# A change to a kernel

A Trainium2 kernel in raw Bass. Each change is traced through the code before it is run; then its result is given, and at the end why.

## The inputs

From the reference program:

~~~python
kernel_name = 'mk_gnn_preln_d4_gnn_r8_0593c1'
~~~

The reference program's inputs, by name, type and shape:

~~~text
x: float32 [6250, 128]
src: int32 [106250]
dst: int32 [106250]
edge_attr_128: float32 [106250, 128]
node_type_3: int32 [6250]
L0_gnn_global_context: float32 [64]
L0_gnn_Wk: float32 [3, 128, 128]
L0_gnn_Wq: float32 [3, 128, 128]
L0_gnn_Wv: float32 [3, 128, 128]
L0_gnn_rel_att: float32 [8, 16, 16]
L0_gnn_rel_msg: float32 [8, 16, 16]
L0_gnn_rel_pri: float32 [8]
L0_gnn_Wa: float32 [3, 128, 128]
L0_gnn_skip: float32 [3]
L0_gnn_ln_g: float32 [128]
L0_gnn_ln_b: float32 [128]
L0_gnn_film_w: float32 [64, 256]
L0_gnn_film_b: float32 [256]
L2_gnn_W_root: float32 [128, 128]
L2_gnn_b_root: float32 [128]
L2_gnn_W_msg: float32 [128, 128]
L2_gnn_W_src: float32 [128, 128]
L2_gnn_W_dst: float32 [128, 128]
L2_gnn_W_edge: float32 [128, 128]
L3_gnn_W_l: float32 [128, 128]
L3_gnn_b_l: float32 [128]
L3_gnn_W_r: float32 [128, 128]
L3_gnn_gamma: float32 [128]
L3_gnn_beta: float32 [128]
~~~

## The kernel

This version passes the check below. Parts that the changes do not touch are left out, as marked.

~~~python
import numpy as np
import concourse.bass as bass
from concourse import mybir
from contextlib import ExitStack
F32 = mybir.dt.float32
BF16 = mybir.dt.bfloat16
I32 = mybir.dt.int32
ALU = mybir.AluOpType
ACT = mybir.ActivationFunctionType
AX = mybir.AxisListType
P = 128
D = 128
HEADS = 8
DH = D // HEADS
TYPES = 3
CTX = 64
EPS = 1e-5
ALIGN = 4
QUAD = 4
RING = 4
DEEP = 8
UNROLL = 8
BEHIND = 3
PIECE = 5
EARLY = 2
GROUP = 16
NEG = -1e30
PAD_NODE = 1 << 20
# ... lines 29 to 49 left out
def wait(eng, sem, value):
    if isinstance(value, int) and value <= 0:
        return
    eng.wait_ge(sem, value)
def build(nc, sz, a):
    NB, NS, T = sz.blocks, sz.slots, sz.tiles
    NQ, PARTS = sz.quads, sz.parts
    LIVE = sz.live
    ctx = ExitStack()
    with ctx:
        def sb(name, shape, dt=F32):
            return ctx.enter_context(nc.sbuf_tensor(name, shape, dt))
        def sem(name):
            return ctx.enter_context(nc.semaphore(name))
        def dram(name, shape, dt=F32):
            return nc.dram_tensor(name, shape, dt, kind="Internal").ap()
# ... lines 66 to 73 left out
        X = sb("X", [P, NS, D])
        H = sb("H", [P, NS, D])
        QTR = sb("QTR", [P, NS * D])
        accw = NS * (D + HEADS + 1)
        fw = sz.span + 2
        ACCR = sb("ACCR", [P, max(NS * 2 * D, accw + 3 * sz.span)])
        FLG = sb("FLG", [P, max(PARTS * fw // 2, 2 * QUAD * 2 * D + T + 2 * P, 3 * T)])
        MV = sb("MV", [P, RING, QUAD, D])
        G = sb("G", [P, RING * QUAD * 2 * D])
        SCR = sb("SCR", [P, 3072])
        S = sb("S", [P, RING, QUAD, P])
        ST = sb("ST", [P, 2, QUAD, P])
        REL = sb("REL", [P, T])
        SRC = sb("SRC", [P, T], I32)
        BROW = sb("BROW", [1, T], I32)
        W = sb("W", [P, TYPES * 3 * D])
        ROWS = sb("ROWS", [P, 5, D])
        ident = sb("ident", [P, P])
        iota = sb("iota", [P, P])
        MASK = sb("MASK", [P, NS, TYPES])
        ALPHA = sb("ALPHA", [P, NS])
        DEG = sb("DEG", [P, NS])
        OUTDEG = sb("OUTDEG", [P, NS])
# ... lines 97 to 99 left out
        LASTK = sb("LASTK", [1, 8], I32)
        QT = QTR[:, 0:NS * D].rearrange("p (b d) -> p b d", d=D)
        acc0 = ACCR[:, 0:accw].rearrange("p (b d) -> p b d", d=D + HEADS + 1)
        acc1 = ACCR[:, 0:NS * D].rearrange("p (b d) -> p b d", d=D)
        acc2 = ACCR[:, 0:NS * 2 * D].rearrange("p (b d) -> p b d", d=2 * D)
        acc3 = acc2[:, :, 0:D]
        STATS = ACCR[:, 0:NS * 6].rearrange("p (b k) -> p b k", k=6)
        AT = ACCR[:, accw:accw + 2 * sz.span].rearrange("p (r g e) -> p r g e", r=2, e=P)
        FMAX = ACCR[:, accw + 2 * sz.span:accw + 3 * sz.span]
        flags = FLG[:, 0:PARTS * fw // 2].bitcast(BF16).rearrange("p (m j) -> p m j", m=PARTS)
        SROW = FLG[0:1, 2 * QUAD * 2 * D:2 * QUAD * 2 * D + T].bitcast(I32)
        TURNS = FLG[0:1, 2 * QUAD * 2 * D + T:2 * QUAD * 2 * D + T + 2 * P].bitcast(I32)
        RHS = FLG[:, 0:2 * QUAD * 2 * D].rearrange("p (r j d) -> p r j d", r=2, j=QUAD)
        G2 = G[:, :].rearrange("p (r j d) -> p r j d", r=RING, j=QUAD)
        G1 = G[:, :].rearrange("p (r j d) -> p r j d", r=DEEP, j=QUAD)
        PSA = ctx.enter_context(nc.psum_tensor("PSA", [P, 2, QUAD, 2 * D], F32))
        PB = [ctx.enter_context(nc.psum_tensor(f"PB{i}", [P, 512], F32)) for i in range(4)]
        PSQ = PSA[:, :, :, :].rearrange("p r j d -> p (r j d)").rearrange("p (r j d) -> p r j d", r=BEHIND + 1, j=QUAD)
        QD = [PB[1 + r][:, :].rearrange("p (j d) -> p j d", j=QUAD) for r in range(2)]
        HOP = PB[3][:, 3 * P:4 * P]
        IOTAP = PB[0][:, 0:P]
        GATEP = PB[3][:, :].rearrange("p (j d) -> p j d", j=QUAD)
        dve_done = sem("dve_done")
        consts = sem("consts")
        def edge_sems(n):
            s = {"onehot_ready": sem(f"onehot_ready_{n}")}
            if n != "scores":
                s |= {k: sem(f"{k}_{n}") for k in ("agg_done", "rows_added")}
            if n != "messages":
                s["gathered"] = [sem(f"gathered{r}_{n}") for r in range(DEEP if n in ("degree", "mean") else RING)]
            return s
        block = ctx.enter_context(nc.Block())
        reg_note = "computed on the chip from the tile's position, always in range"
        def at(i, u, d, ring=RING):
            v = u + d
            i = i + v // UNROLL if v // UNROLL else i
            v %= UNROLL
            return i * UNROLL + v, v % ring, i * (UNROLL // ring) + v // ring, v
        def valid(q):
            return not isinstance(q, int) or 0 <= q < NQ
        def live(q):
            return not isinstance(q, int) or 0 <= q < LIVE
        def position(k):
            m, k = divmod(k, GROUP * sz.chunk)
            g, t = divmod(k, GROUP)
            return m * GROUP * sz.chunk + t * sz.chunk + g
        def gathered_by(q, slot, turn):
            if not isinstance(q, int):
                return (turn + 1) * QUAD * 16
            return 16 * sum(position(k) < LIVE * QUAD for n in range(slot, q + 1, RING) for k in range(n * QUAD, n * QUAD + QUAD))
        def steps(eng, fn, trailing, lead=1):
            for i in range(lead):
                for u in range(UNROLL):
                    fn(i, u)
            if sz.iters > lead + 1:
                with eng.Fori(lead, sz.iters - 1) as i:
                    for u in range(UNROLL):
                        fn(i, u)
            for u in range(UNROLL):
                fn(sz.iters - 1, u)
            for u in range(trailing):
                fn(sz.iters, u)
        LAG = sz.part_iters + 1
# ... lines 163 to 183 left out
        def pairs(eng, fn, trailing):
            n = NS // 2
            for r in range(4):
                fn(r, r % 2)
            if n > 3:
                with eng.Fori(2, n - 1) as i:
                    for r in range(2):
                        fn(i * 2 + r, r)
            for r in range(2):
                fn(NS - 2 + r, r)
            for r in range(trailing):
                fn(NS + r, r)
        TURNS_ALL = sz.turns
        per_iter = UNROLL // QUAD
        def turn_at(i, u, d):
            v = u - d
            i = i + v // UNROLL if v // UNROLL else i
            v %= UNROLL
            if v % QUAD != 1:
                return None
            t, r = i * per_iter + v // QUAD, (v // QUAD) % 2
            return (t, r) if not isinstance(t, int) or 0 <= t < TURNS_ALL else None
        def tiles_by(t, more):
            return min(t * GROUP + more, LIVE * QUAD) if isinstance(t, int) else t * GROUP + more
        def after(d):
            return QUAD * (TURNS_ALL - 1) + 2 + d - NQ
        HIST_STEPS = LIVE // 2
        OUT_KNOWN = HIST_STEPS + BEHIND
        FIRST = max(2 * TURNS_ALL, OUT_KNOWN + 1 + OUT_KNOWN % 2)
        def early_turn(i, u, d, hist):
            v = u - d - FIRST
            if hist or v % 2:
                return None
            t, r = i * (UNROLL // 2) + v // 2, v // 2 % 2
            return (t, r) if not isinstance(t, int) or 0 <= t < TURNS_ALL else None
        def early_steps(eng, fn, last):
            calm = HIST_STEPS // UNROLL
            first = FIRST // UNROLL + 3
            for i in range(2):
                for u in range(UNROLL):
                    fn(i, u, True)
            with eng.Fori(2, calm) as i:
                for u in range(UNROLL):
                    fn(i, u, True)
            for i in range(calm, first):
                for u in range(UNROLL):
                    fn(i, u, i * UNROLL + u < HIST_STEPS)
            with eng.Fori(first, sz.iters - 1) as i:
                for u in range(UNROLL):
                    fn(i, u, False)
            for v in range((sz.iters - 1) * UNROLL, FIRST + 2 * (TURNS_ALL - 1) + last + 1):
                fn(v // UNROLL, v % UNROLL, False)
        def group_of(i, u, d):
            v = u + d
            i = i + v // UNROLL if v // UNROLL else i
            return i * (UNROLL * QUAD // GROUP) + (v % UNROLL) // QUAD
        def CLINE(k):
            return W[0:1, TYPES * D + k * P:TYPES * D + (k + 1) * P]
        def has_block(b):
            return not isinstance(b, int) or 0 <= b < NS
        class Chain:
            def __init__(self, eng, s):
                self.eng, self.sem, self.n = eng, s, 0
            def __call__(self, ins):
                ins.then_inc(self.sem, 1)
                self.n += 1
                self.eng.wait_ge(self.sem, self.n)
        def bc(ap, shape, dim):
            return ap.unsqueeze(dim).to_broadcast(shape)
# ... lines 253 to 261 left out
        KEYS_KNOWN, WINDOWS_KNOWN, TURNS_KNOWN, SIG_IN, FILM_IN, TILES_MASKED, FILM_KNOWN = range(1, 8)
        TOTALS, ORDER_KNOWN, W_COMBINED, TILES_TURNED = range(1, 5)
        turns_in = sem("turns_in")
        tiles_stored = sem("tiles_stored")
        flags_in = sem("flags_in")
        acc_cleared = sem("acc_cleared")
        pool_added = sem("pool_added")
        reordered = sem("reordered")
# ... lines 270 to 291 left out
        NE = NB + 1
        SHIFT = ALIGN.bit_length() - 1
        STORES = 16 * (6 + sz.chunk)
        flag_dmas = HEADS * (PARTS + 1) + 1
        NC = sz.cols
        WK = 3 * D
        TC = -(-sz.edges // P)
        DSTI = G[:, 0:TC].bitcast(I32)
        DSTF = G[:, T:T + TC]
        DSTK = G[:, T:2 * T]
        SRCW = G[:, 2 * T:3 * T].bitcast(I32).rearrange("p (c e) -> p c e", c=NC)
        DSTW = G[:, 3 * T:3 * T + NC * (P + 1)].bitcast(I32).rearrange("p (c e) -> p c e", c=NC)
        SRCF = SCR[:, 0:T].rearrange("p (c e) -> p c e", c=NC)
        RELF = SCR[:, T:2 * T].rearrange("p (c e) -> p c e", c=NC)
        JUNK = SCR[:, 2 * T:2 * T + TC]
        JUNKA = G[:, 2 * T:2 * T + TC]
        VAL = SCR[:, 2 * T:3 * T].rearrange("p (c e) -> p c e", c=NC)
        STARTS = SCR[:, 2 * T:2 * T + T // 2].bitcast(BF16).rearrange("p (c e) -> p c e", c=NC)
        DKF = DSTK.rearrange("p (c e) -> p c e", c=NC)
        KEYW = G[:, 0:T].rearrange("p (c e) -> p c e", c=NC)
        RELB = G[:, T:T + T // 2].bitcast(BF16).rearrange("p (c e) -> p c e", c=NC)
        q0 = [0]
        def cut(n, dt=F32):
            v = QTR[:, q0[0]:q0[0] + n]
            q0[0] += n
            return v if dt == F32 else v.bitcast(dt)
        ON_ACT = NS * 3 // 5
# ... lines 319 to 331 left out
        M = cut(NC * NE).rearrange("p (c b) -> p c b", c=NC)
        MD = cut(NC * NE).rearrange("p (c b) -> p c b", c=NC)
        thrI = cut(NE, I32)
        iotaI = cut(P, I32)
        NTI = cut(NS, I32)
        RELROW0 = S[:, 0:2, :, :].rearrange("p r j e -> p (r j e)").bitcast(BF16).rearrange("p (r e) -> p r e", r=RING)
        SKIP = cut(4)
        SIG = cut(4)
        PRI8 = cut(HEADS)
        KEYS = cut(3 * NB).rearrange("p (k b) -> p k b", k=3)
        DIAG = cut(3 * NB).rearrange("p (k b) -> p k b", k=3)
        PICK = cut(3 * NB).rearrange("p (k b) -> p k b", k=3)
        SORTED = cut(3 * NB).rearrange("p (k b) -> p k b", k=3)
# ... lines 345 to 349 left out
        SF = S[:, :, :, :].rearrange("p r j e -> p (r j e)")
        WKT = SF[:, 0:384].rearrange("p (t d) -> p t d", t=3)
        WVT = SF[:, 384:768].rearrange("p (t d) -> p t d", t=3)
        ATTB, MSGB = SF[:, 768:896], SF[:, 896:1024]
        FILMW = SF[0:CTX, 1024:1280]
        CTXB = SF[0:CTX, 1280:1408]
        CTXC = SF[0:CTX, 1408:1409]
        W3 = W[:, :].rearrange("p (t c) -> p t c", t=TYPES)
        WA = W[:, 0:TYPES * D].rearrange("p (t c) -> p t c", t=TYPES)
        PRI = ROWS[:, 0, :]
        PRJ = G[:, 2048:4096]
        MB = PRJ[:, 0:2 * WK].rearrange("p (r t d) -> p r t d", r=2, t=3)
        HT = PRJ[:, 2 * WK:4 * WK].rearrange("p (r t d) -> p r t d", r=2, t=3)
        STG = PRJ[:, 4 * WK:4 * WK + 4 * D].rearrange("p (r d) -> p r d", r=2)
        def proj_sems(n):
            s = {k: sem(f"{k}_{n}") for k in ("placed", "turned", "copied", "multiplied", "evacuated", "inputs")}
            if n == "typed_qkv":
                s["stored"] = [sem(f"stored{r}_{n}") for r in range(2)]
            return s
# ... lines 369 to 392 left out
        def act_proj(act, n):
            s, (ni, w, cols) = proj[n], proj_w[n]
            def step(b, r):
                act.wait_ge(s["turned"], b + 1)
                wait(act, s["multiplied"], b - 1)
                nc.scalar.copy(HT[:, r, 0:ni, :].rearrange("p t d -> p (t d)"),
                               PB[r][:, 0:ni * P]).then_inc(s["copied"], 1)
            pairs(act, step, 0)
        def dve_proj(dve, n):
            s = proj[n]
            dve.sem_inc(s["inputs"], 1)
            def copy(dst, src):
                return nc.vector.tensor_scalar(dst, src, 1.0, None, ALU.mult)
            def step(b, r):
                if has_block(b):
                    wait(dve, s["turned"], b - 1)
                if has_block(b):
                    src = H if n == 0 else acc0
                    nc.vector.tensor_tensor(
                        MB[:, r, :, :], src[:, bass.ds(b, 1), 0:D].to_broadcast([P, 3, D]),
# ... lines 413 to 432 left out
        def sp_proj(sp, n):
            s = proj[n]
            def step(b, r):
                sp.wait_ge(s["evacuated"], b + 1)
                sp.dma_start(tab2[bass.ds(b * P, P), :], STG[:, r, :]).then_inc(s["stored"][r], 16)
            pairs(sp, step, 0)
# ... lines 439 to 454 left out
        sage = {k: sem(k + "_sage") for k in ("mean_put", "own_put", "sage_turned", "sage_copied", "sage_multiplied", "dve_step", "spread_out",
                                              "rows_normed", "gelu_out", "rows_final")}
        may_go = sem("may_go")
        MIX_STEPS = 4
        GATE_STEPS, GATE_USED, GATE_SPREAD, GATE_FACTORS = 9, 4, 7, 9
        SAGE_STEPS, SAGE_BIASED, SAGE_SPREAD, SAGE_FACTORS, SAGE_SCALED = 7, 1, 3, 5, 7
        rows_read = {0: scored["multiplied"], 2: ps[2]["agg_done"], 3: gated["multiplied"], 4: ps[4]["agg_done"]}
        PROD = SCR[:, 0:1024].rearrange("p (r j d) -> p r j d", r=2, j=QUAD)
        ABUF = SCR[:, 1024:1280].rearrange("p (r c) -> p r c", r=2)
        WMW = D + HEADS + 1
        WM = SCR[:, 1280:1280 + 2 * QUAD * WMW].rearrange("p (r j d) -> p r j d", r=2, j=QUAD)
        AE = SCR[:, 2400:2656].rearrange("p (r c) -> p r c", r=2)
        ATS = SCR[:, 2656:2912].rearrange("p (r e) -> p r e", r=2)
        LOH = SCR[:, 0:2048].bitcast(BF16).rearrange("p (r j c) -> p r j c", r=2 * RING, j=QUAD)
        HIH = SCR[:, 2048:2048 + RING * QUAD * NS].bitcast(BF16).rearrange("p (r j c) -> p r j c", r=2 * RING, j=QUAD)
        HN = SCR[:, 0:2 * D].rearrange("p (r d) -> p r d", r=2)
        HNT = SCR[:, 2 * D:4 * D].rearrange("p (r d) -> p r d", r=2)
        MIXED = SCR[:, 4 * D:8 * D].rearrange("p (r d) -> p r d", r=2)
        HC = LIVE * QUAD
        LO = FLG[:, 0:HC // 2].bitcast(BF16)
        HI = FLG[:, HC // 2:HC].bitcast(BF16)
        SRCPM = FLG[:, HC:2 * HC].bitcast(I32)
        SRCTMP = FLG[:, 2 * HC:3 * HC].bitcast(I32)
        RELROW = SCR[:, 0:512].bitcast(BF16).rearrange("p (r e) -> p r e", r=2)
        FAR = SCR[:, 512:1024]
        EA = SCR[:, 1024:3072].rearrange("p (r j e) -> p r j e", r=RING, j=QUAD)
        MEANS = SCR[:, 0:4 * D].rearrange("p (r k d) -> p r k d", r=2, k=2)
        TURNED = SCR[:, 4 * D:8 * D].rearrange("p (r k d) -> p r k d", r=2, k=2)
        YB = SCR[:, 8 * D:10 * D].rearrange("p (r d) -> p r d", r=2)
        eps_col, minus_p = small[:, 14:15], small[:, 15:16]
        TS = MASK[:, :, :].rearrange("p b t -> p (b t)")[:, 0:32].rearrange("p (r k) -> p r k", r=2)
        ATP = PB[3][:, 0:P]
        AEP = PB[3][:, P:2 * P]
        HISTP = PB[2][:, 0:NS]
        def registers(eng, row, q, most):
            _, values = nc.values_load_multi_w_load_instructions(
                row[0:1, bass.ds(q * QUAD, QUAD)], engines=[eng.engine], min_val=0, max_val=most,
                skip_runtime_bounds_check_because=reg_note)
            return values
        def turn_block(eng, t, row=0):
            return nc.values_load(TURNS[0:1, bass.ds(row * P + t, 1)], engines=[eng.engine], min_val=0, max_val=NB if row == 0 else NB - 2,
                                  skip_runtime_bounds_check_because=reg_note)
        def line_of(tab, b):
            return tab[:, bass.ds(b, 1), :].rearrange("p o d -> p (o d)")
        def in_order(k):
            m, k = divmod(k, GROUP * sz.chunk)
            t, g = divmod(k, sz.chunk)
            return m * GROUP * sz.chunk + g * GROUP + t
        def ordered(v):
            return v.rearrange("o (m g t) -> o m t g", m=PARTS, t=GROUP)
        def pool_gathers(pool, n, rows, table):
            s = ps[n]
            ring = len(s["gathered"])
            for q in range(NQ if n == 0 else LIVE):
                slot, turn = q % ring, q // ring
                if turn:
                    pool.wait_ge(rows_read[n], q - ring + 1)
                    if n == 0:
                        pool.wait_ge(mv_stored[slot], turn * 16)
                    pool.sem_inc(may_go, 1)
                for j in range(QUAD):
                    k = q * QUAD + j if n == 0 else in_order(q * QUAD + j)
                    if n == 0 and position(k) >= LIVE * QUAD:
                        continue
                    nc.gpsimd.indirect_dma_start(
                        out=rows[:, slot, j, :], out_offset=None, in_=table,
                        in_offset=bass.IndirectOffsetOnAxis(ap=SRC[:, k:k + 1], axis=0),
                    ).then_inc(s["gathered"][slot], 16)
        @block.gpsimd
        def _(pool):
            nc.gpsimd.memset(ident[:, :], 0.0).then_inc(consts, 1)
            pool.wait_ge(consts, 1)
            nc.gpsimd.affine_select(out=ident[:, :], in_=ident[:, :], compare_op=ALU.not_equal, fill=1.0,
                                    base=0, pattern=[[-1, P]], channel_multiplier=1)
            nc.gpsimd.iota(iotaI, pattern=[[1, P]], base=0, channel_multiplier=0)
            nc.gpsimd.iota(thrI, pattern=[[P, NE]], base=0, channel_multiplier=0)
            nc.gpsimd.iota(pI, pattern=[[0, 1]], base=0, channel_multiplier=1)
            nc.gpsimd.iota(cI, pattern=[[8, NC]], base=0, channel_multiplier=0).then_inc(c_ready, 1)
            pool.wait_ge(planned, WINDOWS_KNOWN)
            pool.sem_inc(may_go, 1)
            for c in range(NC):
                for src, dst in ((a["src_win"], SRCW), (a["dst_win"], DSTW)):
                    nc.gpsimd.indirect_dma_start(
                        out=dst[:, c, :], out_offset=None, in_=src,
                        in_offset=bass.IndirectOffsetOnAxis(ap=wI[:, c:c + 1], axis=0)).then_inc(windows_in, 16)
            node, steps_done = [P, NS, D], [0]
            def each(out, x, y, op):
                nc.gpsimd.tensor_tensor(out, x, y, op).then_inc(pool_added, 1)
                steps_done[0] += 1
                pool.wait_ge(pool_added, steps_done[0])
            pool.wait_ge(planned, FILM_KNOWN)
            for b in range(0, NS, PIECE):
                some = slice(b, b + PIECE)
                piece = [P, PIECE, D]
                each(acc1[:, some, :], H[:, some, :], bc(ROWS[:, 3, :], piece, 1), ALU.mult)
                each(acc1[:, some, :], acc1[:, some, :], bc(ROWS[:, 2, :], piece, 1), ALU.add)
                each(X[:, some, :], X[:, some, :], acc1[:, some, :], ALU.add)
            pool.wait_ge(tiles_stored, STORES)
            starts = flagd.rearrange("(m g t) e -> t m g e", m=PARTS, t=GROUP)
            with nc.allow_non_contiguous_dma(reason="single flags"):
                for h in range(HEADS):
                    for m in range(PARTS):
                        nc.gpsimd.dma_start(flags[h:P:HEADS, m, 0:sz.span].rearrange("t (g e) -> t g e", e=P),
                                            starts[:, m]).then_inc(flags_in, 16)
                    nc.gpsimd.dma_start(flags[h:P - HEADS:HEADS, :, sz.span:sz.span + 1], starts[1:GROUP, :, 0, 0:1]).then_inc(flags_in, 16)
                run = sz.chunk * GROUP
                if PARTS > 1:
                    nc.gpsimd.dma_start(LASTK[0:1, 1:PARTS], metad[2:3, run - 1:(PARTS - 1) * run:run]).then_inc(flags_in, 16)
            nc.gpsimd.memset(acc0, 0.0).then_inc(acc_cleared, 1)
            for r in range(2):
                pool.wait_ge(proj[0]["stored"][r], 16 * NS // 2)
            pool_gathers(pool, 0, G2, tab2)
            pool.wait_ge(ps[1]["rows_added"], T)
            nc.gpsimd.tensor_copy(SCR[:, 0:T].rearrange("p (m t g) -> p m t g", m=PARTS, t=GROUP), ordered(REL[:, :])).then_inc(reordered, 1)
            pool.wait_ge(reordered, 1)
            nc.gpsimd.tensor_copy(REL[:, :], SCR[:, 0:T]).then_inc(reordered, 1)
            pool.wait_ge(table_out, 16)
            pool_gathers(pool, 2, G1, tab1)
            pool.wait_ge(mixed_out, 16 * TURNS_ALL)
            pool_gathers(pool, 3, G2, tab2)
            pool.wait_ge(rows_stored, 16 * TURNS_ALL)
            pool_gathers(pool, 4, G1, tab1)
        def sp_mixed(sp):
            def store(t, r):
                sp.wait_ge(mixed["staged"], t + 1)
                sp.sem_inc(may_go, 1)
                wait(sp, mixed_out, t * 16)
                sp.sem_inc(may_go, 1)
                b = turn_block(sp, t)
                sp.dma_start(tab2[bass.ds(b * P, P), :], MIXED[:, r, :]).then_inc(mixed_out, 16)
# ... lines 585 to 591 left out
        def sp_edge_rows(sp):
            def step(i, u):
                q, slot, turn, v = at(i, u, 0)
                if live(q):
                    wait(sp, gated["pre_done"], q - RING + 1)
                    sp.sem_inc(may_go, 1)
                    wait(sp, gated["far_known"], q - 1)
                    sp.sem_inc(may_go, 1)
                    sp.dma_start(RELROW[:, v % 2, :], reld.rearrange("(q r) e -> q (r e)", r=QUAD)[bass.ds(q, 1), :]
                                 .to_broadcast([P, QUAD * P])).then_inc(rel_loaded[v % 2], 16)
# ... lines 602 to 610 left out
        def sp_results(sp):
            def store(t):
                sp.wait_ge(sage["rows_final"], t + 1)
                sp.sem_inc(may_go, 1)
                wait(sp, out_stored, t * 16)
                sp.sem_inc(may_go, 1)
                b = turn_block(sp, t, 1)
                sp.dma_start(a["out"][bass.ds(b * P, P), :], line_of(X, b)).then_inc(out_stored, 16)
            store(0)
            with sp.Fori(1, TURNS_ALL) as t:
                store(t)
        def sp_layer0(sp):
            s = ps[0]
            def row(q, slot):
                wait(sp, scored["st_made"], q - RING + 1)
                sp.sem_inc(may_go, 1)
                sp.dma_start(RELROW0[:, slot, :], relt.rearrange("(q r) e -> q (r e)", r=QUAD)[bass.ds(q, 1), :]
                             .to_broadcast([P, QUAD * P])).then_inc(row_loaded[slot], 16)
            def step(i, u, scores, messages):
# ... lines 630 to 633 left out
                if messages and valid(q):
                    sp.wait_ge(mv_stored[slot], (turn + 1) * 16)
                    sp.sem_inc(may_go, 1)
                    wait(sp, weighted["weighted"], q - RING + 1)
                    sp.sem_inc(may_go, 1)
                    sp.dma_start(MV[:, slot, :, :].rearrange("p j d -> p (j d)"),
                                 mvd[bass.ds(q, 1), :, :].rearrange("o p f -> (o p) f")).then_inc(mv_loaded[slot], 16)
                q, slot, turn, _ = at(i, u, 0)
                if scores and valid(q):
                    sp.wait_ge(s["gathered"][slot], gathered_by(q, slot, turn))
                    sp.sem_inc(may_go, 1)
                    sp.dma_start(mvd[bass.ds(q, 1), :, :].rearrange("o p (j d) -> (o p) j d", j=QUAD),
                                 G2[:, slot, :, D:2 * D]).then_inc(mv_stored[slot], 16)
# ... lines 647 to 649 left out
        def row_bc(v, n):
            return v.rearrange("(o n) -> o n", o=1).to_broadcast([P, n])
# ... lines 652 to 716 left out
        def pe_agg(pe, n, q, slot, par, rhs, width, banks=None, depth=2):
            s = ps[n]
            pe.wait_ge(s["onehot_ready"], q + 1)
            wait(pe, s["rows_added"], (q + 1 - depth) * QUAD)
            for j in range(QUAD):
                last = nc.tensor.matmul((PSA if banks is None else banks)[:, par, j, 0:width], S[:, slot, j, :], rhs(j), start=True, stop=True)
            last.then_inc(s["agg_done"], 1)
# ... lines 724 to 740 left out
        def pe_plain(pe, n):
            s = ps[n]
            def step(i, u):
                q, slot, turn, v = at(i, u, 0)
                if n == 4:
                    pe_sage(pe, i, u)
                if not live(q):
                    return
                _, deep, round_, _ = at(i, u, 0, DEEP)
                pe.wait_ge(s["gathered"][deep], (round_ + 1) * 64)
                pe_agg(pe, n, q, slot, slot, lambda j: G1[:, deep, j, :], D, PSQ, BEHIND + 1)
            steps(pe, step, after(3) if n == 4 else 0, 2)
# ... lines 753 to 812 left out
            def hop(lhs, rhs, dst):
                hops[0] += 1
                pe.wait_ge(hop_in, hops[0])
                nc.tensor.matmul(dst, lhs, rhs, start=True, stop=True).then_inc(hop_out, 1)
            def carries(m):
                pe.wait_ge(s["grp_copied"], min((m + 1) * sz.chunk + 1, sz.groups))
                wait(pe, w["grp_copied"], m * sz.chunk)
                for _ in range(2):
                    for _ in range(2):
                        hop(small[:, 0:1], ident[:, :], HOP[0:1, :])
                    hop(CLINE(3), small[0:1, 3:4], HOP[:, 0:1])
                if m:
                    hop(small[:, 0:1], ident[:, :], HOP[0:1, :])
                pe.wait_ge(exp_in, m + 1)
# ... lines 827 to 895 left out
        def _(act):
            turn_no = [0]
            roots = [0]
            def root(t):
                roots[0] += 1
                act.wait_ge(root_in, roots[0])
                nc.scalar.activation(t[:, :], t[:, :], ACT.Sqrt).then_inc(root_out, 1)
            def normalise(src, dst, func):
                root(st2)
                turn_no[0] += 1
                act.wait_ge(factors_known, turn_no[0])
                for b in range(ON_ACT):
                    nc.scalar.activation(dst[:, b, :], src[:, b, :], func, bias=st1[:, b:b + 1],
                                         scale=st2[:, b:b + 1]).then_inc(normed, 1)
            def turn_root(s, i, u, d, every, nth):
                now = turn_at(i, u, d)
                if now:
                    t, r = now
                    act.wait_ge(s["dve_step"], t * every + nth)
                    nc.scalar.activation(TS[:, r, 8:9], TS[:, r, 7:8], ACT.Sqrt, bias=eps_col).then_inc(s["spread_out"], 1)
            def act_degree(act):
                t_ = mixed
                def step(i, u, hist):
                    now = early_turn(i, u, 5, hist)
                    if now:
                        t, r = now
                        act.wait_ge(t_["multiplied"], t + 1)
                        act.sem_inc(may_go, 1)
                        if not isinstance(t, int) or t >= 2:
                            act.wait_ge(mixed_out, (t - 1) * 16)
                            act.sem_inc(may_go, 1)
                        nc.scalar.copy(line_of(QT, turn_block(act, t)), PB[2 + r][:, 2 * D:3 * D])
                        nc.scalar.copy(MIXED[:, r, :], PB[2 + r][:, 0:2 * D]).then_inc(t_["staged"], 1)
# ... lines 929 to 935 left out
                    if now:
                        t, r = now
                        act.wait_ge(t_["factors"], t * 2 + 2)
                        act.sem_inc(may_go, 1)
                        if not isinstance(t, int) or t >= 2:
                            act.wait_ge(t_["multiplied"], t - 1)
                            act.sem_inc(may_go, 1)
                        nc.scalar.activation(HN[:, r, :], line_of(X, turn_block(act, t)), ACT.Relu, bias=TS[:, r, 9:10],
                                             scale=TS[:, r, 8:9]).then_inc(t_["rows_normed"], 1)
                    now = early_turn(i, u, 0, hist)
                    if now:
                        t, r = now
                        act.wait_ge(t_["dve_step"], t * MIX_STEPS + MIX_STEPS)
                        nc.scalar.activation(TS[:, r, 8:9], TS[:, r, 7:8], ACT.Sqrt, bias=eps_col).then_inc(t_["spread_out"], 1)
                    if isinstance(i, int) and i * UNROLL + u == OUT_KNOWN:
                        root(OUTDEG)
                early_steps(act, step, 5)
            act.wait_ge(counted, 1)
            def count(b):
                nc.scalar.activation(JUNKA, DSTF, ACT.Sign, bias=thr_half[:, bass.ds(b, 1)], scale=-1.0,
                                     accum_out=cnt[:, bass.ds(b, 1)]).then_inc(counted_too, 1)
            count(half)
            with act.Fori(half + 1, NE) as b:
                act.wait_ge(counted_too, b - half)
                count(b)
            act.wait_ge(planned, SIG_IN)
            nc.scalar.activation(SIG[:, 0:3], SKIP[:, 0:3], ACT.Sigmoid).then_inc(sig_out, 1)
            normalise(X, H, ACT.Relu)
            act_proj(act, 0)
            s, w = scored, weighted
            def exponentials(m):
                act.wait_ge(exp_in, m + 1)
                nc.scalar.activation(AT[:, m % 2, :, :], FMAX.rearrange("p (g e) -> p g e", e=P), ACT.Exp).then_inc(exp_out, 1)
                act.wait_ge(exp_out, m + 1)
                if m:
                    act.wait_ge(scale_in, m)
                    nc.scalar.activation(CLINE(4)[:, 24:24 + HEADS], CLINE(4)[:, 16:16 + HEADS], ACT.Exp).then_inc(scale_out, 1)
            def ring_group(g):
                flat = AT.rearrange("p r g e -> p (r g e)")
                return flat[:, bass.ds((g % (2 * sz.chunk)) * P, P)]
            def step(i, u, scores, messages):
                q, slot, turn, v = at(i - LAG, u, -1)
                if messages and valid(q) and v % 4 == 0:
                    act.wait_ge(w["grp_turned"], group_of(i - LAG, u, -1) + 1)
                    wait(act, w["weighted"], q - QUAD)
                    nc.scalar.copy(AE[:, (v // 4) % 2, :], AEP).then_inc(w["grp_copied"], 1)
                q, slot, turn, v = at(i - LAG, u, -2)
                if messages and valid(q):
                    wait(act, ps[1]["agg_done"], q - 1)
                    wait(act, w["grp_copied"], group_of(i - LAG, u, -2) + 1)
# ... lines 986 to 1015 left out
            def spread_rows(q, turn, v):
                act.wait_ge(rel_loaded[v % 2], (turn + 1) * 16)
                nc.scalar.activation(FAR, RELROW[:, v % 2, :], ACT.Square, bias=minus_p).then_inc(s["far_known"], 1)
                wait(act, s["pre_done"], q - 1)
                act.wait_ge(s["far_known"], q + 1)
                nc.scalar.activation(ST[:, v % 2, :, :].rearrange("p j e -> p (j e)"), FAR, ACT.Relu, bias=1.0, scale=-1.0
                                     ).then_inc(s["st_made"], 1)
            def step(i, u):
# ... lines 1024 to 1036 left out
                if now:
                    t, r = now
                    act.wait_ge(settled["dve_step"], t * GATE_STEPS + GATE_FACTORS)
                    wait(act, rows_stored, t * 16)
                    act.sem_inc(may_go, 1)
                    b = turn_block(act, t)
                    nc.scalar.activation(line_of(H, b), line_of(X, b), ACT.Relu, bias=TS[:, r, 9:10],
# ... lines 1044 to 1048 left out
            def step(i, u):
# ... lines 1050 to 1068 left out
                if now:
                    t, r = now
                    wait(act, s["sage_turned"], t - 1)
                    act.sem_inc(may_go, 1)
                    nc.scalar.copy(MEANS[:, r, 1, :], line_of(H, turn_block(act, t))).then_inc(s["own_put"], 1)
            steps(act, step, after(6), 2)
        def plain(dve, n, onehot, row_adder, more=None, trailing=BEHIND):
            def step(i, u):
                q, slot, turn, v = at(i, u, -BEHIND)
                add = row_adder(n, acc3, D, q, slot, banks=PSQ)
                add(0)
                q, slot, turn, v = at(i, u, 0)
                if live(q):
                    onehot(n, q, slot)
                add(1)
                add(2)
                add(3)
                if more:
                    more(i, u)
            steps(dve, step, trailing, 2)
            dve.wait_ge(ps[n]["rows_added"], LIVE * QUAD)
        def degree(dve, onehot, row_adder, stats, factors, out_known):
            t_ = mixed
            def step(i, u, hist):
                q, slot, turn, v = at(i, u, -BEHIND)
                add = row_adder(2, acc3, D, q, slot, banks=PSQ)
                q, slot, turn, v = at(i, u, 0)
                hist = hist and live(q)
                def low(k):
                    cols = bass.ds(q * (2 * QUAD) + k * QUAD, QUAD)
                    return nc.vector.tensor_tensor(LOH[:, (2 * v + k) % (2 * RING), :, :], bc(IOTAP, [P, QUAD, P], 1),
                                                   LO[:, cols].unsqueeze(2).to_broadcast([P, QUAD, P]), ALU.is_equal)
                def high(k):
                    cols = bass.ds(q * (2 * QUAD) + k * QUAD, QUAD)
                    return nc.vector.tensor_tensor(HIH[:, (2 * v + k) % (2 * RING), :, :], bc(IOTAP[:, 0:NS], [P, QUAD, NS], 1),
                                                   HI[:, cols].unsqueeze(2).to_broadcast([P, QUAD, NS]), ALU.is_equal)
                add(0)
                if live(q):
                    onehot(2, q, slot)
                add(1)
                if hist:
                    low(0)
                    high(0)
                add(2)
                if hist:
                    low(1)
                    high(1).then_inc(hist_ready, 1)
                add(3)
                if isinstance(i, int) and i * UNROLL + u == OUT_KNOWN:
                    out_known()
                now = early_turn(i, u, 6, hist)
                if now:
                    t, r = now
                    dve.wait_ge(t_["staged"], t + 1)
                    dve.sem_inc(may_go, 1)
                    dve.wait_ge(t_["rows_normed"], min(t + 3, TURNS_ALL) if isinstance(t, int) else t + 3)
                    dve.sem_inc(may_go, 1)
                    wait(dve, t_["settled"], t)
                    row = line_of(X, turn_block(dve, t))
                    nc.vector.tensor_tensor(row, row, PB[2 + r][:, 3 * D:4 * D], ALU.add).then_inc(t_["settled"], 1)
                now = early_turn(i, u, 1, hist)
                if now:
                    t, r = now
                    factors(t_["factors"], t_, t, r)
                now = early_turn(i, u, 0, hist)
                if now:
                    t, r = now
                    wait(dve, ps[2]["rows_added"], tiles_by(t, 0))
                    dve.sem_inc(may_go, 1)
                    wait(dve, t_["rows_normed"], t)
                    dve.sem_inc(may_go, 1)
                    wait(dve, t_["settled"], t - 2)
                    stats(t_["dve_step"], t, r)
            early_steps(dve, step, 6)
            dve.wait_ge(ps[2]["rows_added"], LIVE * QUAD)
        @block.vector
        def _(dve):
            c = Chain(dve, dve_done)
            v_ = nc.vector
            def onehot(n, q, slot):
                if n == 1:
                    wait(dve, ps[1]["agg_done"], q - 1)
                else:
                    wait(dve, ps[n]["agg_done"], q - RING + 1)
                return v_.tensor_tensor(S[:, slot, :, :], bc(IOTAP, [P, QUAD, P], 1),
                                        REL[:, bass.ds(q * QUAD, QUAD)].unsqueeze(2).to_broadcast([P, QUAD, P]),
                                        ALU.is_equal).then_inc(ps[n]["onehot_ready"], 1)
            def row_adder(n, acc, width, q, par, on=True, banks=PSA):
                s = ps[n]
                if not (on and (valid if n == 1 else live)(q)):
                    return lambda j: None
                blocks = registers(dve, BROW, q, NB)
                def add(j):
                    rows = acc[:, bass.ds(blocks[j], 1), :].rearrange("p o d -> p (o d)")
                    if j == 0:
                        dve.wait_ge(s["agg_done"], q + 1)
                    wait(dve, s["rows_added"], q * QUAD + j)
                    v_.tensor_tensor(rows, rows, banks[:, par, j, 0:width], ALU.add).then_inc(s["rows_added"], 1)
                return add
# ... lines 1168 to 1191 left out
            class TurnChain:
                def __init__(self, s, base):
                    self.sem, self.n, self.base = s, 0, base
                def __call__(self, ins):
                    ins.then_inc(self.sem, 1)
                    self.n += 1
                    dve.wait_ge(self.sem, self.base + self.n)
            def turn_stats(c_, s, row, r):
                c_(v_.bn_stats(TS[:, r, 0:6], row))
                dve.sem_inc(may_go, 1)
                c_(v_.bn_aggr(TS[:, r, 6:8], TS[:, r, 0:6]))
            def turn_factors(c_, s, t, r):
                dve.wait_ge(s["spread_out"], t + 1)
                c_(v_.reciprocal(TS[:, r, 8:9], TS[:, r, 8:9]))
                c_(v_.tensor_scalar(TS[:, r, 9:10], TS[:, r, 6:7], TS[:, r, 8:9], -1.0, ALU.mult, ALU.mult))
            norms, roots = [0], [0]
            node = [P, NS, D]
            def root(t):
                dve.sem_inc(root_in, 1)
                roots[0] += 1
                dve.wait_ge(root_out, roots[0])
                c(v_.reciprocal(t[:, :], t[:, :]))
            def over(ap):
                return ap.unsqueeze(2).to_broadcast(node)
            def vec(k):
                return bc(ROWS[:, k, :], node, 1)
# ... lines 1218 to 1364 left out
            def hop():
                dve.sem_inc(hop_in, 1)
                hops[0] += 1
                dve.wait_ge(hop_out, hops[0])
            def to_row(column, dst):
                c(v_.tensor_copy(small[:, 0:1], column))
                hop()
                c(v_.tensor_copy(dst, HOP[0:1, :].rearrange("o (t h) -> o h t", h=HEADS)))
# ... lines 1373 to 1378 left out
            def maxima(m):
                if m == 0:
                    dve.wait_ge(flags_in, 16 * flag_dmas)
                    dve.wait_ge(acc_cleared, 1)
                dve.wait_ge(s["grp_copied"], (m + 1) * sz.chunk)
                wait(dve, exp_out, m)
# ... lines 1385 to 1421 left out
            def rescale(m):
# ... lines 1423 to 1432 left out
                b = nc.values_load(block_col, engines=[dve.engine], min_val=0, max_val=NB,
                                   skip_runtime_bounds_check_because=reg_note)
                row = acc0[:, bass.ds(b, 1), :].rearrange("p o d -> p (o d)")
                sums = row[:, 0:D].rearrange("p (h d) -> p h d", h=HEADS)
                c(v_.tensor_tensor(sums, sums, small[:, 4:4 + HEADS].unsqueeze(2).to_broadcast([P, HEADS, DH]), ALU.mult))
                c(v_.tensor_tensor(row[:, D:D + HEADS], row[:, D:D + HEADS], small[:, 4:4 + HEADS], ALU.mult))
            def step(i, u, scores, messages):
                q, slot, turn, v = at(i - LAG, u, -4)
                add = row_adder(1, acc0, WMW, q, v % 2, messages)
                add(0)
                qm, mslot, mturn, mv = at(i - LAG, u, -2)
# ... lines 1444 to 1479 left out
            dve.wait_ge(ps[1]["rows_added"], T)
            c(v_.tensor_copy(DEG[:, :], acc0[:, :, D + HEADS:D + HEADS + 1].rearrange("p b o -> p (b o)")))
            probs = acc0[:, :, D:D + HEADS]
            c(v_.tensor_scalar(probs, probs, 0.5, None, ALU.max))
            c(v_.reciprocal(probs, probs))
            for h in range(HEADS):
                c(v_.tensor_tensor(acc0[:, :, h * DH:(h + 1) * DH], acc0[:, :, h * DH:(h + 1) * DH],
                                   acc0[:, :, D + h:D + h + 1].to_broadcast([P, NS, DH]), ALU.mult))
            dve.wait_ge(w_next, 16)
            dve_proj(dve, 1)
# ... lines 1490 to 1499 left out
            c(v_.reciprocal(st1[:, :], st1[:, :]))
            dve.wait_ge(hist_in, 16)
            c(v_.tensor_scalar(SRCTMP, SRCPM, P - 1, None, ALU.bitwise_and))
            c(v_.tensor_copy(LO, SRCTMP))
            c(v_.tensor_scalar(SRCTMP, SRCPM, 7, None, ALU.logical_shift_right))
            c(v_.tensor_copy(HI, SRCTMP))
            dve.wait_ge(reordered, 2)
            dve.wait_ge(rows_in, 16 * (1 + PARTS))
            dve.wait_ge(turns_in, 16)
            def out_known():
                c(v_.tensor_scalar(OUTDEG[:, :], HISTP, 1.0, 1.0, ALU.add, ALU.max))
                root(OUTDEG)
            def mix_factors(s, s_, t, r):
                turn_factors(TurnChain(s, t * 2), s_, t, r)
            def mix_stats(s, t, r):
                b = turn_block(dve, t)
                both, x_row = line_of(acc2, b), line_of(X, b)
                c_ = TurnChain(s, t * MIX_STEPS)
                c_(v_.scalar_tensor_tensor(x_row, both[:, 0:D], OUTDEG[:, bass.ds(b, 1)], x_row, ALU.mult, ALU.add))
                dve.sem_inc(may_go, 1)
                c_(v_.memset(both, 0.0))
                dve.sem_inc(may_go, 1)
                turn_stats(c_, mixed, x_row, r)
            degree(dve, onehot, row_adder, mix_stats, mix_factors, out_known)
            s, s_ = gated, settled
            def chain(t, done):
                return TurnChain(s_["dve_step"], t * GATE_STEPS + done)
            def step(i, u):
                q, slot, turn, v = at(i, u, 0)
                if live(q):
                    onehot(3, q, slot)
                q, slot, turn, v = at(i, u, -1)
                if live(q):
                    dve.wait_ge(s["gate_done"], 2 * q + 2)
                    v_.tensor_tensor(RHS[:, v % 2, :, 0:D], G2[:, slot, :, D:2 * D], GATEP, ALU.mult).then_inc(s["multiplied"], 1)
                q, slot, turn, v = at(i, u, -2)
                add = row_adder(3, acc2, 2 * D, q, v % 2)
                for j in range(QUAD):
                    add(j)
                now = turn_at(i, u, 4)
                if now:
                    t, r = now
                    turn_factors(chain(t, GATE_SPREAD), s_, t, r)
                    dve.sem_inc(may_go, 1)
                now = turn_at(i, u, 0)
                if now:
                    t, r = now
                    both = line_of(acc2, turn_block(dve, t))
                    c_ = chain(t, 0)
                    wait(dve, ps[3]["rows_added"], tiles_by(t, 0))
                    c_(v_.tensor_scalar(both[:, D:2 * D], both[:, D:2 * D], 1e-6, None, ALU.max))
                    dve.sem_inc(may_go, 1)
                    c_(v_.reciprocal(both[:, D:2 * D], both[:, D:2 * D]))
                now = turn_at(i, u, 1)
                if now:
                    t, r = now
                    b = turn_block(dve, t)
                    both, x_row = line_of(acc2, b), line_of(X, b)
                    c_ = chain(t, 2)
                    wait(dve, s_["rows_normed"], t)
                    wait(dve, ps[3]["rows_added"], tiles_by(t, QUAD))
                    c_(v_.tensor_tensor(both[:, 0:D], both[:, 0:D], both[:, D:2 * D], ALU.mult))
                    c_(v_.tensor_tensor(x_row, x_row, both[:, 0:D], ALU.add))
                now = turn_at(i, u, 2)
                if now:
                    t, r = now
                    b = turn_block(dve, t)
                    used = line_of(acc3, b)
                    c_ = chain(t, GATE_USED)
                    wait(dve, ps[3]["rows_added"], tiles_by(t, 2 * QUAD))
                    c_(v_.tensor_scalar(used, used, 0.0, None, ALU.mult))
                    dve.sem_inc(may_go, 1)
                    turn_stats(c_, s_, line_of(X, b), r)
            steps(dve, step, after(4), 2)
            dve.wait_ge(ps[3]["rows_added"], LIVE * QUAD)
            s_ = sage
            def sage_rows(i, u):
# ... lines 1577 to 1584 left out
                if now:
                    t, r = now
                    c_ = TurnChain(s_["dve_step"], t * SAGE_STEPS + SAGE_FACTORS)
                    dve.wait_ge(s_["rows_normed"], t + 1)
                    c_(v_.tensor_tensor(YB[:, r, :], YB[:, r, :], ROWS[:, 1, :], ALU.mult))
                    c_(v_.tensor_tensor(YB[:, r, :], YB[:, r, :], ROWS[:, 2, :], ALU.add))
                now = turn_at(i, u, 5)
                if now:
                    t, r = now
                    c_ = TurnChain(s_["dve_step"], t * SAGE_STEPS + SAGE_SPREAD)
                    turn_factors(c_, s_, t, r)
                now = turn_at(i, u, 4)
                if now:
                    t, r = now
                    c_ = TurnChain(s_["dve_step"], t * SAGE_STEPS)
                    dve.wait_ge(s_["sage_multiplied"], t + 1)
                    wait(dve, s_["rows_final"], t - 1)
                    c_(v_.tensor_tensor(YB[:, r, :], PB[2 + r][:, 0:D], ROWS[:, 0, :], ALU.add))
                    turn_stats(c_, s_, YB[:, r, :], r)
                now = turn_at(i, u, 1)
                if now:
# ... lines 1606 to 1612 left out
def kernel(x, src, dst, edge_attr_128, node_type_3, **w):
# ... lines 1614 to 1620 left out
    def padded(v, n, value):
        out = np.full((n,) + v.shape[1:], value, v.dtype)
        out[:v.shape[0]] = v
        return out
    def windows(v, value, before=0):
        v = np.concatenate([np.full(before, value, v.dtype), padded(v, sz.edge_end + P, value)])
        return cont(np.lib.stride_tricks.sliding_window_view(v, P + before)[::ALIGN])
    def by_head(m):
        out = np.zeros((D, D), m.dtype)
        for h in range(HEADS):
            out[h * DH:(h + 1) * DH, h * DH:(h + 1) * DH] = m[h]
        return out
# ... lines 1633 to 1651 left out
    for name, v in arrays.items():
        feeds[f"in_{name}"] = cont(v)
        a[name] = nc.dram_tensor(f"in_{name}", v.shape, mybir.dt.from_np(v.dtype), kind="ExternalInput").ap()
    a["out"] = nc.dram_tensor("out_x", (sz.nodes, D), F32, kind="ExternalOutput").ap()
# ... lines 1656 to 1658 left out
~~~

## The check

Each version is built for the chip and then run in the instruction-level simulator with its race detector on. The run must end, and the outputs must be finite and agree with the reference within bounds. A version can fail by a data race, a semaphore race, a deadlock, NaN or inf, wrong values, a read of memory that it has not written, or a refusal by the build. The simulator fills memory that was never written with NaN and refuses most reads of bytes that still belong to an earlier tile.

## Change 1, to the kernel above

~~~diff
--- before.py
+++ after.py
@@ -560,7 +560,7 @@
                 run = sz.chunk * GROUP
                 if PARTS > 1:
                     nc.gpsimd.dma_start(LASTK[0:1, 1:PARTS], metad[2:3, run - 1:(PARTS - 1) * run:run]).then_inc(flags_in, 16)
-            nc.gpsimd.memset(acc0, 0.0).then_inc(acc_cleared, 1)
+            nc.gpsimd.memset(ACCR[:, :], 0.0).then_inc(acc_cleared, 1)
             for r in range(2):
                 pool.wait_ge(proj[0]["stored"][r], 16 * NS // 2)
             pool_gathers(pool, 0, G2, tab2)
@@ -1124,6 +1124,7 @@
                     dve.wait_ge(t_["rows_normed"], min(t + 3, TURNS_ALL) if isinstance(t, int) else t + 3)
                     dve.sem_inc(may_go, 1)
                     wait(dve, t_["settled"], t)
+                    dve.sem_inc(may_go, 1)
                     row = line_of(X, turn_block(dve, t))
                     nc.vector.tensor_tensor(row, row, PB[2 + r][:, 3 * D:4 * D], ALU.add).then_inc(t_["settled"], 1)
                 now = early_turn(i, u, 1, hist)
@@ -1138,6 +1139,7 @@
                     wait(dve, t_["rows_normed"], t)
                     dve.sem_inc(may_go, 1)
                     wait(dve, t_["settled"], t - 2)
+                    dve.sem_inc(may_go, 1)
                     stats(t_["dve_step"], t, r)
             early_steps(dve, step, 6)
             dve.wait_ge(ps[2]["rows_added"], LIVE * QUAD)
@@ -1517,7 +1519,7 @@
                 c_ = TurnChain(s, t * MIX_STEPS)
                 c_(v_.scalar_tensor_tensor(x_row, both[:, 0:D], OUTDEG[:, bass.ds(b, 1)], x_row, ALU.mult, ALU.add))
                 dve.sem_inc(may_go, 1)
-                c_(v_.memset(both, 0.0))
+                c_(v_.tensor_scalar(both, both, 0.0, None, ALU.mult))
                 dve.sem_inc(may_go, 1)
                 turn_stats(c_, mixed, x_row, r)
             degree(dve, onehot, row_adder, mix_stats, mix_factors, out_known)
~~~

### Trace

1. The diff, hunk by hunk.
- Pool's clear widens from `acc0` (`ACCR[:, 0:accw]`) to all of `ACCR`; it still increments `acc_cleared` by 1.
- `degree`, first block: one more `dve.sem_inc(may_go, 1)` after the `settled` wait for `t`.
- `degree`, second block: one more after the `settled` wait for `t - 2`.
- `mix_stats`: `memset(both, 0.0)` becomes `tensor_scalar(both, both, 0.0, None, ALU.mult)`. `both` is a 256-column line of `acc2`, updated in place, with its old contents now read.

2. Widened clear, bytes. `accw = NS * (D + HEADS + 1)` is 137·NS. `ACCR` is `max(NS * 2 * D, accw + 3 * sz.span)` wide. The added bytes are AT at accw, FMAX at accw + 2·span, and any tail up to 256·NS. The operand is a plain F32 SBUF tile, legal for a GpSimd memset, and no allocation grows.

3. Can the wider clear meet an earlier user? `acc1` ends at 128·NS and `STATS` at 6·NS, both below accw, so neither reaches the added bytes. Pool's own film writes are each waited through `pool_added`. The other printed early views lie in other buffers, such as G, SCR, QTR, S and FLG. The added columns have no printed user before this point.

4. Can it erase live AT or FMAX? For m = 0, `maxima` begins with `dve.wait_ge(flags_in, 16 * flag_dmas)` and `dve.wait_ge(acc_cleared, 1)`. ACT's `exponentials(0)` writes AT only after `act.wait_ge(exp_in, m + 1)`. The body of `maxima` and the raising of `exp_in` are left out; the printed head places FMAX work after the clear. For m = 1 and the last part, Pool never repeats the clear. Completion is what raises `acc_cleared`, since the increment is on the memset itself.

5. The two new increments. No printed line waits on `may_go`, so no threshold can be met early. At t = 0 the `settled` waits are skipped by `wait` and the increment passes at once. At t = 3 the second block waits `settled` ≥ 1, increments, then runs `turn_block`. At t = TURNS_ALL - 1 the form is the same. No data wait is removed or moved.

6. Does the replacement keep the count? At t = 0, `TurnChain(s, 0)` counts 1 for the scalar_tensor_tensor, 2 for the zeroing, 3 for bn_stats and 4 for bn_aggr. At t = 3 the base is 12 and the end is 16. ACT waits `t * MIX_STEPS + MIX_STEPS`, giving 4 and 16. The replacement is again one instruction with one increment.

7. Is the in-place read ordered? The first instruction reads `both[:, 0:D]`, and the chain waits for its completion before the multiply. `stats` is preceded by the `rows_added` wait. The Trainium skill's VectorE page says the drain alone does not protect a same-engine read after write; here the chain semaphore does. That page also warns of partial overlap in two-port modes, but source and destination here are the same pattern element by element. `tensor_scalar` has one tensor input with an immediate, legal in SBUF.

8. What does the multiply read in `both[:, D:2 * D]`? Layer 2 adds only into `acc3`, width D. Block b's upper half is columns 256b + 128 to 256b + 255. For low b it lies inside the old acc0, for higher b in AT, FMAX or the tail. Whether left-out lines 1490 to 1499 clear all of acc2 or only acc3 is unseen. In the narrower case the tail would have been unwritten, and the multiply would read memory that was never written. The widened memset has written every one of those bytes, so the never-written case closes.

9. Could finite storage have become inf or NaN since? acc0 holds sums, its probabilities pass `max 0.5` before `reciprocal`, and DEG's column holds counts. AT holds exponentials, which feed the turning toward AEP through PE; an inf there would already spoil the products. FMAX is the input of Exp, and the printed fill `NEG = -1e30` times 0 is -0. The exact writers are partly left out, but no printed line creates a non-finite value.

10. Does -0 matter? Layer 3 adds into the row, and -0 plus x is x. An untouched denominator goes through `ALU.max` with 1e-6, and a numerator of -0 stays zero. Dummy block NB behaves like the others.

11. Cross-engine order on the upper half: the old memset already wrote those bytes at this place, so AT's last ACT access had to precede it. A read added at that position by the same instruction needs no further edge beyond those writes' completion.

12. Weighing. No hunk changes a threshold or removes an order. The riskiest new access is the read of `both[:, D:2 * D]`, closed by `nc.gpsimd.memset(ACCR[:, :], 0.0)` with the `acc_cleared` wait in `maxima`. Remaining doubt is a non-finite leftover or an unseen early user of ACCR's upper columns. A pass is forecast.

Verdict before the run: it passes the check (chance of passing: 87 in 100).

### Result

The version failed with a data race.

~~~text
RaceCondition: Single-core race (core 0)
WRITE(ACCR) without proper synchronization with prior op WRITE(ACCR) which is Pool instruction #121, but this WRITE is only synchronized with Pool instructions through #55.
Prior Instruction I-232 :  PL Memset out=[dt.float32@ACCR_set:[[12800, 128], [1, 12800]]] mode=Const constant=0  update:S[acc_cleared]++1
Current Instruction I-26733 : ACT TensorCopy wait:S[grp_turned_scores]>=1 out=[dt.float32@ACCR_set+6850:[[12800, 128], [1, 128]]] in=[dt.float32@PB3_set:[[512, 128], [1, 128]]]  update:S[grp_copied_scores]++1
~~~

## Trying a fix

The message names Pool's memset of all 12800 ACCR columns as the prior write and an ACT copy of 128 columns from PB3 at offset 6850 as the current one. 12800 is 256·NS, so NS is 50 and accw is 137·50 = 6850: the copy fills AT's first line. It waits on `grp_turned_scores` only, likely in a left-out line, and happens before `exponentials(0)`, since `maxima` needs `grp_copied`. ACT never waits for `acc_cleared`, and Pool issues its gathers without waiting for the memset. The old clear ended at column 6850; the line clearing `ACCR[:, :]` set this off. As long as the clear covers `AT`, the repair must order the clear's completion before ACT's AT writes. A wait after `act_proj(act, 0)` covers all of them; DVE already waits in `maxima`.

~~~diff
--- before.py
+++ after.py
@@ -963,4 +963,5 @@
             normalise(X, H, ACT.Relu)
             act_proj(act, 0)
+            act.wait_ge(acc_cleared, 1)
             s, w = scored, weighted
             def exponentials(m):
~~~

The ACT wait is met only when the memset completes, so each later AT copy and exponential follows it. A circular wait is unlikely: before the clear Pool needs `tiles_stored`, and the projection ACT owes Pool is already issued. The count stays 1, no space is added, and the DVE wait stands. What remains is a non-finite leftover under the multiply by zero, or another unseen user of the upper columns. A pass is likely. Chance of passing: 85 in 100.

The patched version passed the check.

The run confirms that ordering ACT after the clear removes the reported race without a deadlock; the patched version was not run on a chip. It cures the fault and keeps the whole change. It gives up any overlap between Pool's clear and ACT's score work before the first copy. "ACT never waits for `acc_cleared`" holds for the printed lines only. The two `may_go` hunks had no run of their own.

## Why change 1 failed

Two engines may write the same bytes only if a semaphore chain carries the first write's completion to the second. The Trainium skill's overview says that engines synchronize only through semaphores and calls unsynced concurrent access a real hazard. Before the change, disjoint columns protected these writes: the clear covered `acc0` alone, and ACT's copy began where it ended. On a chip a late clear would zero copied scores; whether the timing falls so is not run.

The trace in hindsight. Step 4 went wrong. It asked whether the clear could erase live `AT`, but named only `exponentials` as ACT's writer, gated by `exp_in`. Beside that it relied on the wait in `maxima`. That wait holds DVE, and by itself cannot hold back an ACT write that comes earlier.

The printed code hinted at an earlier writer. `ring_group` slices `AT` by group number on ACT, `ATP` is PB3's first 128 columns, and `maxima` itself waits for `grp_copied` to reach `(m + 1) * sz.chunk`. No printed ACT line waited on `acc_cleared`. The line of the copy itself is left out; its columns and its wait are known from the message.

Step 3 spoke of no printed user "before this point", which is program order on Pool and says nothing of ACT running alongside. Step 12 wrongly chose the later read of `both[:, D:2 * D]` as the riskiest new access and rested on the same DVE wait; it kept an unseen early user of the upper columns only as a remaining doubt, and its forecast of a pass was wrong. The patched version keeps that read, the in-place multiply and the added `may_go` increments.

To carry over. When a clear is widened over bytes aliased by other views, list every engine's accesses to each newly covered view. Those of the old contents must be ordered before the clear, and for the later ones find that engine's own wait on the clear's semaphore, or a chain reaching it. A wait on another engine that comes after the write does not protect it.
